# Four-layer conditioned sequence model with edge-conditioned attention over four batches

A Trainium2 kernel in raw Bass, and a series of changes to it. Each change is traced through the code, then its result is given.

The kernel runs three attention layers and one edge-conditioned layer for four batches, with activations held transposed in `xT`. A Python `schedule` builds one list of steps, each with heavy phases (`gv`, `attention`) and light phases (`norm`, `edges`, `mlp`, `layer1` and others), and every compute engine issues its share of each phase by walking that list. PSUM is shared by plan: `S_PLAN` alternates two score banks, `WORK` alternates two work banks, and a producer waits for the reader of the entry two places earlier. Counting semaphores carry the dependencies, also between instructions of one engine, and Pool keeps in `latest` the last value of its `pairsum_ready` and `layer1` signals so that the `memset` of `big` can wait for all of them.

## The inputs

The reference program's inputs, by name, type and shape:

~~~text
x: float32 [4, 256, 128]
cond_1024: float32 [4, 128]
mask_BxSxSx11_ik0: int32 [4, 256, 256, 11]
L0_cond_W_mod: float32 [128, 768]
L0_cond_b_mod: float32 [768]
L0_cond_W_qkv: float32 [128, 3072]
L0_cond_W_out: float32 [1024, 128]
L0_cond_b_out: float32 [128]
L0_cond_W1: float32 [128, 512]
L0_cond_b1: float32 [512]
L0_cond_W2: float32 [512, 128]
L0_cond_b2: float32 [128]
L1_cond_W_self: float32 [128, 256]
L1_cond_b_self: float32 [128]
L1_cond_w_bias: float32 [11]
L1_cond_b_bias: float32 []
L1_cond_Wq: float32 [2, 128, 128]
L1_cond_bq: float32 [2, 128]
L1_cond_Wk: float32 [2, 128, 128]
L1_cond_bk: float32 [2, 128]
L1_cond_Wout: float32 [2, 16, 8, 128]
L1_cond_bout: float32 [2, 128]
L2_cond_ln_g: float32 [128]
L2_cond_ln_b: float32 [128]
L2_cond_Wg: float32 [128, 128]
L2_cond_bg: float32 [128]
L2_cond_Wb: float32 [128, 128]
L2_cond_bb: float32 [128]
L2_cond_Wqkv: float32 [384, 128]
L2_cond_bqkv: float32 [384]
L2_cond_Wp: float32 [128, 128]
L2_cond_bp: float32 [128]
L2_cond_W1: float32 [512, 128]
L2_cond_b1: float32 [512]
L2_cond_W2: float32 [128, 512]
L2_cond_b2: float32 [128]
L3_cond_Wqkv: float32 [128, 384]
L3_cond_Wproj: float32 [128, 128]
L3_cond_bproj: float32 [128]
L3_cond_W1: float32 [128, 512]
L3_cond_b1: float32 [512]
L3_cond_W2: float32 [512, 128]
L3_cond_b2: float32 [128]
L3_cond_g1: float32 [128]
L3_cond_be1: float32 [128]
L3_cond_g2: float32 [128]
L3_cond_be2: float32 [128]
L3_cond_Wada: float32 [128, 768]
L3_cond_bada: float32 [768]
~~~

## The kernel

This version passes the check below. Parts that the changes do not touch are left out, as marked.

~~~python
import math
from contextlib import ExitStack
import concourse.bass as bass
from concourse import mybir
ALU = mybir.AluOpType
ACT = mybir.ActivationFunctionType
AX_X = mybir.AxisListType.X
F32 = mybir.dt.float32
BF16 = mybir.dt.bfloat16
I32 = mybir.dt.int32
B, T, D = 4, 256, 128
ROOMS = 2
H_ROOMS = 3
NT = T // 128
H = 16
DH0 = 64
DH = D // H
FF = 512
FC = FF // 128
NG, NL = 20, 11
NEG = -9000000000000000.0
MASKED = -1.0e30
EPS = 1e-5
# ... lines 24 to 27 left out
VEC_COLS = dict(mods=14, b_out0=1, b2_0=1, b1_0=4, b_self=1, bq1=2, bk1=2, bout1=2,
                ln_g=1, ln_b=1, bq2=1, bk2=1, bp=1, bproj=1, b2_3=1, b1_3=4, g1=1, be1=1, g2=1, be2=1, cond=4)
def columns(widths):
    at, out = 0, {}
    for name, n in widths.items():
        out[name] = (at, at + n)
        at += n
    return out, at
# ... lines 36 to 39 left out
VEC_AT, VEC_N = columns(VEC_COLS)
(SC0A, SH0A, G0A, GB0A, SC0B, SH0B, G0B, GB0B, SC2, SH2, G2, GB2,
 SC3A, SH3A, G3A, GB3A, SC3B, SH3B, G3B, GB3B) = range(20)
MODS = 20
POOLF = ACTF = DVEF = True
GH = 4
GROUPS = H // GH
ST_LAG = GH + 2
PV_LAG = ST_LAG + 2
O_LAG = PV_LAG + 1
STEPS = H + O_LAG + 1
PT_RING = 3
EXP_LN_SET = "natural_log_exp_and_others"
GELU_SET = "gelu_and_others"
PARTS = 3
SLOTS = PARTS * PARTS
HEADS_PER_O = {0: 2, 2: 4, 3: 4}
EXP_SCALE = {0: float(DH0) ** -0.5, 2: 1.0, 3: float(DH) ** -0.5}
L1_UNITS = 2 * NT
L1_LAG = 5
ATTENTIONS = [(layer, b) for layer in (0, 2, 3) for b in range(B)]
HEAVY = [phase for layer, b in ATTENTIONS for phase in ([("gv", b)] if layer == 0 else []) + [("attention", layer, b)]]
def before(layer, b):
    return [("norm", "0a", b)] if layer == 0 else [("norm", f"{layer}a", b), ("qkv", layer, b)]
def after(layer, b):
    return {0: [("norm", "0b", b), ("mlp", 0, b), ("layer1", b)], 2: [("norm", "2b", b)],
            3: [("norm", "3b", b), ("mlp", 3, b)]}[layer]
LIGHT = before(0, 0) + before(0, 1) + [("edges", b) for b in range(B)]
for _n, _a in enumerate(ATTENTIONS):
    LIGHT += before(*ATTENTIONS[_n + ROOMS]) if _n + ROOMS < len(ATTENTIONS) else []
    LIGHT += [("project", *_a)] + after(*_a)
FM_TICK = 4
Y_TICK = 3
TICKS = dict(norm=FM_TICK + 2, edges=8, gv=H // 2 + 2 * NT + 1, attention=2 * STEPS, project=2, mlp=Y_TICK + 2, layer1=7 + L1_UNITS + L1_LAG + 1, qkv=5)
STACK_TICKS = 18
EXTRA = 3
U_BASE = {a: H * n for n, a in enumerate(ATTENTIONS)}
G_BASE = {a: GROUPS * n for n, a in enumerate(ATTENTIONS)}
O_BASE = {a: sum(H // HEADS_PER_O[x[0]] for x in ATTENTIONS[:n]) for n, a in enumerate(ATTENTIONS)}
NORMS = [p for p in LIGHT if p[0] == "norm"]
NORMS_TO_H = [p for p in NORMS if p[1] != "2b"]
X_UPDATES = [p for p in LIGHT if p[0] in ("project", "mlp", "layer1") or p[:2] == ("norm", "2b")]
QKVS = [p for p in LIGHT if p[0] == "qkv"]
MLPS = [p for p in LIGHT if p[0] == "mlp"]
def x_before(phase):
    earlier = [p for p in LIGHT[:LIGHT.index(phase)] if p in X_UPDATES and p[-1] == phase[-1]]
    return X_UPDATES.index(earlier[-1]) + 1 if earlier else 0
def x_after(*phase):
    return X_UPDATES.index(phase) + 1
def h_after(name, b):
    return NORMS_TO_H.index(("norm", name, b)) + 1
def mT_step_of(group):
    return GH * (group + 1) + 1
SCORE_TICKS = 2 * H - 1
def schedule():
    order, ticks, ended = [], {}, {}
    step = 0
    def tick(phase):
        order[-1][phase in LIGHT].append(phase)
        ticks[phase] = ticks.get(phase, 0) + 1
        if ticks[phase] == TICKS[phase[0]]:
            ended[phase] = step
    def can_start(phase):
        name, *args = phase
        if name == "gv":
            return ("norm", "0a", *args) in ended
        if name == "attention":
            layer, b = args
            n = ATTENTIONS.index((layer, b))
            if n >= ROOMS and ("project", *ATTENTIONS[n - ROOMS]) not in ended:
                return False
            return ticks.get(("gv", b), 0) >= 2 if layer == 0 else ended.get(("qkv", layer, b), step) + STACK_TICKS <= step
        if name == "project":
            return ("attention", *args) in ended
        if name == "norm" and args[0] == "0a":
            return args[1] < H_ROOMS or ("attention", 0, args[1] - H_ROOMS) in ended
        if name == "qkv":
            return ticks.get(("attention", *ATTENTIONS[ATTENTIONS.index(tuple(args)) - ROOMS]), 0) > SCORE_TICKS
        return True
    while len(ended) < len(HEAVY) + len(LIGHT):
        order.append(([], []))
        last = None
        for phase in HEAVY:
            if phase not in ended and (phase in ticks or (can_start(phase) and (
                    last is None or last[0] == "gv" or ticks.get(last, 0) > SCORE_TICKS))):
                tick(phase)
            last = phase
        extra = step % EXTRA == 0 and any(p[:2] == ("attention", 0) for p in order[-1][0])
        for _ in range(2 if extra else 1):
            phase = next((p for p in LIGHT if p not in ended), None)
            if phase and (phase in ticks or can_start(phase)):
                tick(phase)
        step += 1
    return order
def walk(phases, light_first=False):
    going = {}
    for heavy, light in SCHEDULE:
        for phase in light + heavy if light_first else heavy + light:
            if phase not in going:
                name, *args = phase
                going[phase] = phases[name](*args) if name in phases else iter(())
            next(going[phase], None)
def mT_step(i):
    return next((g for g in range(GROUPS) if mT_step_of(g) == i), None)
SCHEDULE = schedule()
def s_plan():
    plan = []
    def gv(b):
        for n in range(H // 2):
            plan.append(("G", n, b))
            yield
        for t in range(NT):
            for name in ("V by act", "V by dve"):
                plan.append((name, t, b))
                yield
    def attention(*a):
        for i in range(STEPS):
            if i < H:
                plan.append(("s", U_BASE[a] + i))
            yield
            if mT_step(i) is not None:
                plan.append(("mT", G_BASE[a] + mT_step(i)))
            yield
    walk(dict(gv=gv, attention=attention))
    return plan
S_PLAN = s_plan()
S_BANK_OF = {key: n % 2 for n, key in enumerate(S_PLAN)}
def o_at(layer, i):
    v, n = i - O_LAG, HEADS_PER_O[layer]
    return v // n if 0 <= v < H and v % n == n - 1 else None
def work_plan():
    plan = []
    def norm(name, b):
        plan.append(("tok", name, b))
        for _ in range(FM_TICK):
            yield
        plan.append(("fm", name, b))
        yield
    def project(layer, b):
        plan.append(("proj", layer, b))
        yield
    def mlp(layer, b):
        plan.extend(("ff", layer, c, b) for c in range(2))
        for _ in range(Y_TICK):
            yield
        plan.append(("y", layer, b))
        yield
# ... lines 187 to 206 left out
    def qkv(layer, b):
        plan.extend([("qk", layer, b), ("v", layer, b)])
        yield
    walk(dict(norm=norm, project=project, mlp=mlp, layer1=layer1, qkv=qkv))
    return {key: n for n, key in enumerate(plan)}
WORK = work_plan()
def cond_seq_kernel(nc, x_t, adj, w0, wqk0, w1, w2, w3, wp2, wproj3, vecs, rows, out_t):
    with ExitStack() as ctx:
        def sb(name, shape, dt=F32):
            return ctx.enter_context(nc.sbuf_tensor(name, shape, dt))
        def sem(name):
            return ctx.enter_context(nc.semaphore(name))
# ... lines 219 to 294 left out
        psum = ctx.enter_context(nc.psum_tensor("psum", [128, 8, 512], F32))
        S_BANK, ST_BANK, O_BANK, W_BANK = 0, 2, 4, 6
        scratch = nc.dram_tensor("scratch", [ROOMS, PARTS, 2, D, T], BF16).ap()
# ... lines 298 to 309 left out
        def col(at, name, i=0, n=1):
            return vec[:, VEC_AT[name][0] + i:VEC_AT[name][0] + i + n]
        with nc.Block() as block:
# ... lines 313 to 329 left out
            def _(pool):
                done = [0]
                def step(ins):
                    done[0] += 1
                    ins.then_inc(consts_step, 1)
                    pool.wait_ge(consts_step, done[0])
                nc.gpsimd.memset(wpad[2][:], 0.0).then_inc(pads_zero, 1)
                nc.gpsimd.memset(wpad[3][:], 0.0).then_inc(pads_zero, 1)
                step(nc.gpsimd.memset(ident[:], 0.0))
                step(nc.gpsimd.affine_select(out=ident[:], in_=ident[:], compare_op=ALU.not_equal, fill=1.0, base=0,
                                             pattern=[[-1, 128]], channel_multiplier=1))
                nc.gpsimd.tensor_copy(identb[:], ident[:]).then_inc(consts, 1)
                step(nc.gpsimd.memset(sel[:], 0.0))
                for part in range(2):
                    step(nc.gpsimd.affine_select(out=sel[:], in_=sel[:], compare_op=ALU.not_equal, fill=1.0,
                                                 base=-GH * part, pattern=[[-1, GH], [0, 128]], channel_multiplier=1))
                step(nc.gpsimd.memset(mask_qk[:], 0.0))
                step(nc.gpsimd.memset(mask_kq[:], 0.0))
                step(nc.gpsimd.affine_select(out=mask_qk[:], in_=mask_qk[:], compare_op=ALU.is_ge, fill=MASKED, base=0,
                                             pattern=[[-1, 128]], channel_multiplier=1))
                step(nc.gpsimd.affine_select(out=mask_kq[:], in_=mask_kq[:], compare_op=ALU.is_ge, fill=MASKED, base=0,
                                             pattern=[[1, 128]], channel_multiplier=-1))
                step(nc.gpsimd.memset(mask1[:], 1.0))
                step(nc.gpsimd.affine_select(out=mask1[:], in_=mask1[:], compare_op=ALU.is_ge, fill=0.0, base=0,
                                             pattern=[[-DH, H], [0, NG]], channel_multiplier=1))
                step(nc.gpsimd.affine_select(out=mask1[:], in_=mask1[:], compare_op=ALU.is_ge, fill=0.0, base=DH - 1,
# ... lines 356 to 371 left out
            def _(act):
                act.wait_ge(weights_in, 16 * 16)
                nc.scalar.activation(silu[:, 0, :], col(0, "cond", 0, B), ACT.Exp, scale=-1.0).then_inc(act_exp_c, 1)
                for n in range(4):
                    act.wait_ge(a0_full, n + 1)
                    nc.scalar.copy(a0[:, 4 * n:4 * n + 4, :], psum[:, n % 2, :]).then_inc(a0_free, 1)
            @block.vector
            def _(dve):
                done = [0]
                def step(ins):
                    done[0] += 1
                    ins.then_inc(setup_step, 1)
                    dve.wait_ge(setup_step, done[0])
                dve.wait_ge(weights_in, 16 * 16)
                dve.wait_ge(act_exp_c, 1)
                step(nc.vector.tensor_scalar(silu[:, 1, :], silu[:, 0, :], 1.0, None, ALU.add))
                step(nc.vector.reciprocal(silu[:, 2, :], silu[:, 1, :]))
                nc.vector.tensor_tensor(silu[:, 0, :], silu[:, 2, :], col(0, "cond", 0, B), ALU.mult).then_inc(silu_ready, 1)
                dve.wait_ge(mods_full, 1)
                bm = col(0, "mods", 0, 14)
                step(nc.vector.tensor_tensor(raw[:, :, :], psum[:, 2, 0:14 * B].rearrange("p (c b) -> p c b", b=B),
                                             bm.unsqueeze(2).broadcast_to([128, 14, B]), ALU.add))
                def mod(i):
                    return mods_all[:, i, :]
                def block_mods(base, sc, sh, gate, bias):
                    nc.vector.tensor_scalar(mod(base), raw[:, sc, :], 1.0, None, ALU.add)
                    nc.vector.tensor_copy(mod(base + 1), raw[:, sh, :])
                    nc.vector.tensor_copy(mod(base + 2), raw[:, gate, :])
                    step(nc.vector.tensor_scalar(mod(base + 3), raw[:, gate, :], bias, None, ALU.mult))
                block_mods(SC0A, 1, 0, 2, col(0, "b_out0"))
                block_mods(SC0B, 4, 3, 5, col(0, "b2_0"))
                block_mods(SC3A, 7, 6, 8, col(0, "bproj"))
                block_mods(SC3B, 10, 9, 11, col(0, "b2_3"))
                for sc, g, be in ((SC3A, "g1", "be1"), (SC3B, "g2", "be2")):
                    step(nc.vector.scalar_tensor_tensor(out=mod(sc + 1), in0=mod(sc), scalar=col(0, be), in1=mod(sc + 1),
                                                        op0=ALU.mult, op1=ALU.add))
                    step(nc.vector.tensor_scalar(mod(sc), mod(sc), col(0, g), None, ALU.mult))
                nc.vector.tensor_scalar(mod(SC2), raw[:, 12, :], col(0, "ln_g"), None, ALU.mult)
                nc.vector.scalar_tensor_tensor(out=mod(SH2), in0=raw[:, 12, :], scalar=col(0, "ln_b"), in1=raw[:, 13, :],
                                               op0=ALU.mult, op1=ALU.add)
                step(nc.vector.memset(mod(G2), 1.0))
                step(nc.vector.tensor_scalar(mod(GB2), mod(G2), col(0, "bp"), None, ALU.mult))
                nc.vector.tensor_scalar(bq1s[:], col(0, "bq1", 0, 2), float(DH) ** -0.5, None, ALU.mult)
                nc.vector.tensor_tensor(bout1[:], col(0, "bout1", 0), col(0, "bout1", 1), ALU.add)
# ... lines 416 to 480 left out
        adjw_ready = sem("adjw_ready")
        cond_step = sem("cond_step")
        nz_ready = sem("nz_ready")
        sf_ready = sem("sf_ready")
# ... lines 485 to 490 left out
        amax_ready = sem("amax_ready")
        aff_shifted = sem("aff_shifted")
        aff_exp = sem("aff_exp")
        asum_ready = sem("asum_ready")
# ... lines 495 to 499 left out
        def slot(key):
            return WORK[key] % 2
        def bank(key):
            return psum[:, W_BANK + slot(key), :]
        def wait_full(eng, key):
            eng.wait_ge(work_full[slot(key)], WORK[key] // 2 + 1)
        read_by = {}
        in_order = list(WORK)
        def wait_free(pe, key):
            if WORK[key] >= 2:
                signal, value = read_by[in_order[WORK[key] - 2]]
                pe.wait_ge(signal, value)
        def s_bank(*key):
            return psum[:, S_BANK + S_BANK_OF[key], :]
        def wait_s_bank_free(pe, *key):
            at = S_PLAN.index(key)
            if at >= 2:
                kind, n, *b = S_PLAN[at - 2]
                reader, of_batch = {"s": (max_done, 0), "mT": (mT_ready, 0), "G": (g_ready, H // 2),
                                    "V by act": (v_by_act, NT), "V by dve": (v_by_dve, NT)}[kind]
                pe.wait_ge(reader, n + 1 + (of_batch * b[0] if b else 0))
        def mod(i, b):
            return mods_all[:, i, b:b + 1]
        with nc.Block() as block:
            @block.sync
            def _(sp):
                for b in range(B):
                    sp.dma_start(xT[:, b, :], x_t[b]).then_inc(x_loaded[b], 16)
                for b in range(B):
                    if b >= ROOMS:
                        sp.wait_ge(cond_step, 7 * (b - ROOMS) + 4)
                    for n in range(NT):
                        nodes = slice(n * 128, (n + 1) * 128)
# ... lines 533 to 559 left out
            def _(pool):
                zeros = [0]
                latest = {}
                def attention(layer, b):
                    q0 = 128 if layer == 3 else 0
                    for i in range(STEPS):
                        yield
                        if 0 <= i - ST_LAG < H:
                            u = U_BASE[layer, b] + i - ST_LAG
                            pool.wait_ge(pt_ready, u + 1)
                            if u >= 2:
                                pool.wait_ge(pt_used, u - 1)
                            nc.gpsimd.tensor_tensor(pairsum[:, u % 2, q0:T], pt[:, u % PT_RING, q0:T],
                                                    pt[:, u % PT_RING, T:2 * T - q0], ALU.add
                                                    ).then_inc(pairsum_ready, 1)
                            latest[pairsum_ready] = u + 1
                        n = i - H - ST_LAG
                        if layer == 0 and b >= B - ROOMS and n >= 0:
                            for signal, value in latest.items():
                                pool.wait_ge(signal, value)
                            if n == 0:
                                pool.wait_ge(st_full, U_BASE[layer, b] + H)
                            nc.gpsimd.memset(big[64:128, b % ROOMS, n * H * T // 4:(n + 1) * H * T // 4], 0.0
                                             ).then_inc(stack_zero, 1)
                            zeros[0] += 1
                            pool.wait_ge(stack_zero, zeros[0])
                        yield
                def layer1(b):
                    first = L1_UNITS * b
                    for _ in range(7):
                        yield
                    for i in range(L1_UNITS + 4):
                        if i < L1_UNITS:
                            pool.wait_ge(aff_masked, first + i + 1)
                            if i == 0:
                                pool.wait_ge(cond_step, 7 * (b + 1))
                            t, d = i // 2, i % 2
                            bias = bias1[:, b, d, t * NG:(t + 1) * NG].unsqueeze(1).broadcast_to([128, H, NG])
                            nc.gpsimd.tensor_tensor(aff[:, i], aff[:, i], bias, ALU.add).then_inc(aff_biased, 1)
                            latest[aff_biased] = first + i + 1
                        w = i - 1
                        if 0 <= w < L1_UNITS:
                            pool.wait_ge(amax_ready, first + w + 1)
                            pool.wait_ge(aff_biased, first + w + 1)
                            nc.gpsimd.tensor_tensor(aff[:, w], aff[:, w],
                                                    amax[:, w, :].unsqueeze(2).broadcast_to([128, H, NG]),
                                                    ALU.subtract).then_inc(aff_shifted, 1)
                            latest[aff_shifted] = first + w + 1
                        w = i - 3
                        if 0 <= w < L1_UNITS:
                            pool.wait_ge(arec_ready, first + w + 1)
                            if w >= 2:
                                wait_full(pool, ("wT", w - 2, b))
                            nc.gpsimd.tensor_tensor(wgt[:, w % 2, :, 0:NG], aff[:, w],
                                                    arec[:, w, :].unsqueeze(2).broadcast_to([128, H, NG]),
                                                    ALU.mult).then_inc(wgt_ready, 1)
                            latest[wgt_ready] = first + w + 1
                        yield
                walk(dict(attention=attention, layer1=layer1), light_first=POOLF)
            @block.scalar
            def _(act):
                def norm(name, b):
                    n = NORMS.index(("norm", name, b))
                    yield
                    yield
                    act.wait_ge(mv_ready, NT * (n + 1))
                    nc.scalar.activation(lnv[:], mv[:, :, 1], ACT.Ln, bias=eps[:, 0:1]
                                         ).then_inc(lnv_ready, 1)
                    act.wait_ge(lnv_ready, n + 1)
                    nc.scalar.activation(rstd[:], lnv[:], ACT.Exp, scale=-0.5).then_inc(rstd_ready, 1)
                def gv(b):
                    act.wait_ge(h_ready, h_after("0a", b))
                    nc.scalar.copy(hTb[:, b % H_ROOMS], hT0[:, b % H_ROOMS]).then_inc(hb_ready, 1)
                    for n in range(H // 2):
                        yield
                        act.wait_ge(g_ready, H // 2 * b + n + 1)
                        nc.scalar.copy(gTb[:, b % ROOMS, 2 * n:2 * n + 2], gT[:, b % ROOMS, 2 * n:2 * n + 2]
                                       ).then_inc(gb_ready, 1)
                    for t in range(NT):
                        if b >= ROOMS:
                            act.wait_ge(pt_used, U_BASE[0, b - ROOMS] + H)
                        act.wait_ge(v_full, 2 * (NT * b + t) + 1)
                        nc.scalar.copy(v0[:, b % ROOMS, t, 0:512], s_bank("V by act", t, b)).then_inc(v_by_act, 1)
                        yield
                        yield
                def attention(layer, b):
                    width = NT * T if layer != 3 else T + 128
                    for i in range(STEPS):
                        yield
                        g = mT_step(i)
                        if g is not None:
                            at = G_BASE[layer, b] + g
                            act.wait_ge(mT_full, at + 1)
                            nc.scalar.copy(mT[:, at % 2, :], s_bank("mT", at)[:, 0:T // 2].bitcast(BF16)
                                           ).then_inc(mT_ready, 1)
                        if 0 <= i - ST_LAG < H:
                            u = U_BASE[layer, b] + i - ST_LAG
                            act.wait_ge(st_full, u + 1)
                            if u >= PT_RING:
                                act.wait_ge(pt_used, u - PT_RING + 1)
                            nc.scalar.activation(pt[:, u % PT_RING, 0:width], psum[:, ST_BANK + u % 2, 0:width],
                                                 ACT.Exp, scale=EXP_SCALE[layer]).then_inc(pt_ready, 1)
                        o = o_at(layer, i)
                        if o is not None:
                            o += O_BASE[layer, b]
                            act.wait_ge(pt_used, U_BASE[layer, b] + i - O_LAG + 1)
                            if o >= 2:
                                act.wait_ge(o_done, o - 1)
                            nc.scalar.activation(rden[:, o % 2, :], psum[:, O_BANK + o % 2, T:2 * T],
                                                 ACT.Ln).then_inc(lnsum_ready, 1)
                            act.wait_ge(lnsum_ready, o + 1)
                            nc.scalar.activation(rden[:, o % 2, :], rden[:, o % 2, :], ACT.Exp, scale=-1.0,
                                                 bias=(lnd if layer == 2 else zero)[:, 0:1]).then_inc(rden_ready, 1)
                        yield
                def mlp(layer, b):
                    yield
                    nc.scalar.preload_act_table_set(GELU_SET)
                    for c in range(FC):
                        key = ("ff", layer, c // 2, b)
                        wait_full(act, key)
                        done = FC * MLPS.index(("mlp", layer, b)) + c + 1
                        nc.scalar.activation(ff[:, c, :], bank(key)[:, (c % 2) * T:(c % 2 + 1) * T], ACT.Gelu,
                                             bias=col(0, "b1_0" if layer == 0 else "b1_3", c)
                                             ).then_inc(ff_ready, 1)
                        read_by[key] = (ff_ready, done)
                    nc.scalar.preload_act_table_set(EXP_LN_SET)
                def layer1(b):
                    first = L1_UNITS * b
                    for _ in range(3):
                        yield
# ... lines 690 to 703 left out
                    for i in range(L1_UNITS + 4):
                        w = i - 2
                        if 0 <= w < L1_UNITS:
                            act.wait_ge(aff_shifted, first + w + 1)
                            nc.scalar.activation(aff[:, w], aff[:, w], ACT.Exp).then_inc(aff_exp, 1)
                        w = i - 4
                        if 0 <= w < L1_UNITS:
# ... lines 711 to 714 left out
                            nc.scalar.copy(wT[:, w % 2, :], bank(key)).then_inc(wT_ready, 1)
                            read_by[key] = (wT_ready, first + w + 1)
                        yield
                def qkv(layer, b):
# ... lines 719 to 734 left out
                nc.scalar.preload_act_table_set(EXP_LN_SET)
                walk(dict(norm=norm, gv=gv, attention=attention, mlp=mlp, layer1=layer1, qkv=qkv), light_first=ACTF)
            @block.vector
            def _(dve):
                xbs = [0]
                xb_at = [0] * B
                def residual(b, x_updates, gb):
                    if x_updates:
                        dve.wait_ge(x_ready, x_updates)
                    else:
                        dve.wait_ge(x_loaded[b], 16)
                    xbs[0] += 1
                    xb_at[b] = xbs[0]
                    nc.vector.tensor_scalar(xb[:, b], xT[:, b], mod(gb, b), None, ALU.add).then_inc(xb_ready, 1)
                def gated(key, b, gate, x_updates):
                    wait_full(dve, key)
                    dve.wait_ge(xb_ready, xb_at[b])
                    nc.vector.scalar_tensor_tensor(out=xT[:, b], in0=bank(key)[:, 0:T], scalar=mod(gate, b),
                                                   in1=xb[:, b], op0=ALU.mult, op1=ALU.add
                                                   ).then_inc(x_ready, 1)
                    read_by[key] = (x_ready, x_updates)
                def norm(name, b):
# ... lines 757 to 777 left out
                    residual(b, x_before(("norm", name, b)), gb)
                    for _ in range(FM_TICK - 2):
                        yield
                    wait_full(dve, fm)
# ... lines 782 to 787 left out
                    else:
                        if name == "0a" and b >= H_ROOMS:
                            dve.wait_ge(st_full, U_BASE[0, b - H_ROOMS] + H)
                        nc.vector.tensor_scalar(hT0[:, b % H_ROOMS] if name == "0a" else hL[:], bank(fm)[:, 0:T],
# ... lines 792 to 795 left out
                def gv(b):
                    for n in range(H // 2):
                        if b >= ROOMS and n == 0:
                            dve.wait_ge(st_full, U_BASE[0, b - ROOMS] + H)
                        dve.wait_ge(g_full, H // 2 * b + n + 1)
# ... lines 801 to 803 left out
                    for t in range(NT):
# ... lines 805 to 809 left out
                        yield
                def attention(layer, b):
                    for i in range(STEPS):
                        if i < H:
                            u = U_BASE[layer, b] + i
                            at = G_BASE[layer, b] + i // GH
                            g, j = at % 2, i % GH
                            bk = s_bank("s", u)
                            dve.wait_ge(s_full, u + 1)
                            if layer == 3:
                                nc.vector.tensor_reduce(negm[:, g, 0, j:j + 1], bk[:, 0:128], AX_X, ALU.max,
                                                        negate=True)
                                ins = nc.vector.tensor_reduce(negm[:, g, 1, j:j + 1], bk[:, 128:384], AX_X,
                                                              ALU.max, negate=True)
                            else:
                                ins = nc.vector.tensor_reduce(negm[:, g, :, j], bk.rearrange("p (q k) -> p q k", q=NT),
                                                              AX_X, ALU.max, negate=True)
                            ins.then_inc(max_done, 1)
                            if j == GH - 1:
                                dve.wait_ge(max_done, u + 1)
                                if at >= 2:
                                    dve.wait_ge(mT_full, at - 1)
                                hi, lo = m2[:, g, :, 0:GH], m2[:, g, :, GH:2 * GH]
                                nc.vector.tensor_copy(hi, negm[:, g]).then_inc(negm_hi, 1)
                                dve.wait_ge(negm_hi, at + 1)
                                nc.vector.tensor_tensor(lo, negm[:, g], hi, ALU.subtract).then_inc(m2_ready, 1)
                        yield
                        o = o_at(layer, i)
                        if o is not None:
                            c = o
                            o += O_BASE[layer, b]
                            dve.wait_ge(rden_ready, o + 1)
                            nc.vector.tensor_tensor(oT[:, b % ROOMS, c, :], psum[:, O_BANK + o % 2, 0:T],
                                                    rden[:, o % 2, :], ALU.mult).then_inc(o_done, 1)
                        yield
                def project(layer, b):
                    yield
                    gated(("proj", layer, b), b, {0: G0A, 2: G2, 3: G3A}[layer], x_after("project", layer, b))
                def mlp(layer, b):
                    for _ in range(Y_TICK + 1):
                        yield
                    gated(("y", layer, b), b, {0: G0B, 3: G3B}[layer], x_after("mlp", layer, b))
                def edges(b):
                    adj_m = [adj_s[:, b % ROOMS, d].rearrange("p i (m l) -> p (i m) l", l=NL) for d in range(2)]
                    wb = wbias[:, 0:NL].unsqueeze(1).broadcast_to([128, NT * NG, NL])
                    dve.wait_ge(adj_loaded[b], 16 * 2 * NT)
                    if b:
                        dve.wait_ge(cond_step, 7 * b)
                    for d in range(2):
                        yield
                        nc.vector.tensor_tensor(adj_w[:, d], adj_m[d], wb, ALU.mult).then_inc(adjw_ready, 1)
                    for d in range(2):
                        yield
                        nc.vector.tensor_reduce(cond1[:, d], adj_m[d], AX_X, ALU.add).then_inc(cond_step, 1)
                    for d in range(2):
                        yield
                        dve.wait_ge(adjw_ready, 2 * b + d + 1)
                        nc.vector.tensor_reduce(vb1[:, d], adj_w[:, d], AX_X, ALU.add).then_inc(cond_step, 1)
                    yield
                    dve.wait_ge(cond_step, 7 * b + 4)
                    nc.vector.tensor_scalar(keep1[:, b], cond1[:], 0.0, None, ALU.is_gt).then_inc(cond_step, 1)
                    dve.wait_ge(cond_step, 7 * b + 5)
                    nc.vector.tensor_scalar(cond1[:], keep1[:, b], 1.0, -NEG, ALU.subtract, ALU.mult
                                            ).then_inc(cond_step, 1)
                    dve.wait_ge(cond_step, 7 * b + 6)
                    nc.vector.scalar_tensor_tensor(out=bias1[:, b], in0=vb1[:], scalar=wbias[:, NL:NL + 1],
                                                   in1=cond1[:], op0=ALU.add, op1=ALU.add
                                                   ).then_inc(cond_step, 1)
                    yield
                def layer1(b):
                    first = L1_UNITS * b
                    yield
                    wait_full(dve, ("nz", b))
# ... lines 883 to 911 left out
                    for i in range(L1_UNITS + L1_LAG):
                        w = i - 5
                        if 0 <= w < L1_UNITS:
# ... lines 915 to 918 left out
                            if w:
                                dve.wait_ge(y1_sum, first + w)
                            nc.vector.tensor_tensor(sfb[:, t * 128:(t + 1) * 128], bank(key)[:, 0:128],
                                                    sfb[:, t * 128:(t + 1) * 128], ALU.add).then_inc(y1_sum, 1)
                            read_by[key] = (y1_sum, first + w + 1)
                        if i < L1_UNITS:
                            t, d = i // 2, i % 2
                            wait_full(dve, ("s1", i, b))
                            keep = keep1[:, b, d, t * NG:(t + 1) * NG].unsqueeze(1).broadcast_to([128, H, NG])
                            nc.vector.tensor_tensor(aff[:, i], bank(("s1", i, b))[:, 0:H * NG].rearrange(
                                "p (h m) -> p h m", h=H), keep, ALU.mult).then_inc(aff_masked, 1)
                            read_by["s1", i, b] = (aff_masked, first + i + 1)
                        w = i - 1
                        if 0 <= w < L1_UNITS:
                            dve.wait_ge(aff_biased, first + w + 1)
                            nc.vector.tensor_reduce(amax[:, w, :], aff[:, w], AX_X, ALU.max).then_inc(amax_ready, 1)
                        w = i - 2
                        if 0 <= w < L1_UNITS:
                            dve.wait_ge(aff_exp, first + w + 1)
                            nc.vector.tensor_reduce(asum[:, w, :], aff[:, w], AX_X, ALU.add).then_inc(asum_ready, 1)
                            dve.wait_ge(asum_ready, first + w + 1)
                            nc.vector.reciprocal(arec[:, w, :], asum[:, w, :]).then_inc(arec_ready, 1)
                        yield
                    dve.wait_ge(y1_sum, first + L1_UNITS)
                    nc.vector.scalar_tensor_tensor(out=xT[:, b], in0=sfb[:], scalar=0.0, in1=xT[:, b],
                                                   op0=ALU.max, op1=ALU.add).then_inc(x_ready, 1)
                def qkv(layer, b):
# ... lines 946 to 972 left out
                    nc.vector.tensor_tensor(parts[:, b % ROOMS, 2], rest[:, b % ROOMS], parts[:, b % ROOMS, 1], ALU.subtract
                                            ).then_inc(part3_ready, 1)
                walk(dict(norm=norm, gv=gv, attention=attention, project=project, mlp=mlp, edges=edges,
                          layer1=layer1, qkv=qkv), light_first=DVEF)
            @block.tensor
            def _(pe):
                def done(ins, key):
                    ins.then_inc(work_full[slot(key)], 1)
                def norm(name, b):
# ... lines 982 to 991 left out
                    done(ins, key)
                    for _ in range(FM_TICK):
                        yield
                    key = ("fm", name, b)
# ... lines 996 to 1001 left out
                def gv(b):
# ... lines 1003 to 1010 left out
                    for t in range(NT):
                        for n, key in enumerate((("V by act", t, b), ("V by dve", t, b))):
# ... lines 1013 to 1016 left out
                            yield
                def attention(layer, b):
                    hpo = HEADS_PER_O[layer]
                    if layer != 0:
# ... lines 1021 to 1043 left out
                    def shift_rows(g):
                        wait_s_bank_free(pe, "mT", g_base + g)
                        pe.wait_ge(m2_ready, g_base + g + 1)
                        dst = s_bank("mT", g_base + g)[:, 0:T // 2].bitcast(BF16)
                        for q in range(NT):
                            ins = nc.tensor.transpose(dst[:, q * 128:(q + 1) * 128], m2[:, (g_base + g) % 2, q, :],
                                                      identb[:])
                        ins.then_inc(mT_full, 1)
# ... lines 1052 to 1075 left out
                    def values(h):
# ... lines 1077 to 1080 left out
                        at = m * (h % hpo)
                        if h == 0 and layer == 0:
                            pe.wait_ge(v_by_act, NT * (b + 1))
                            pe.wait_ge(v_by_dve, NT * (b + 1))
# ... lines 1085 to 1116 left out
                def project(layer, b):
                    chunks = H // HEADS_PER_O[layer]
                    key = ("proj", layer, b)
                    wait_free(pe, key)
                    pe.wait_ge(o_done, O_BASE[layer, b] + chunks)
                    w = (w0s[:, W0_AT["out"][0]:W0_AT["out"][1]].rearrange("p (c n) -> p c n", c=8) if layer == 0
                         else wpad[layer])
                    for c in range(chunks):
                        ins = nc.tensor.matmul(bank(key)[:, 0:T], w[:, c, :], oT[:, b % ROOMS, c, :],
                                               start=(c == 0), stop=(c == chunks - 1))
                    done(ins, key)
                    yield
# ... lines 1129 to 1149 left out
                def layer1(b):
                    first = L1_UNITS * b
                    def w1(name, d=0):
                        at = W1_AT[name][0] + d * D
                        return w1s[:, at:at + D]
# ... lines 1155 to 1190 left out
                    for i in range(L1_UNITS + L1_LAG):
                        w = i - 5
                        if 0 <= w < L1_UNITS:
                            key, d = ("y1", w, b), w % 2
                            wait_free(pe, key)
                            pe.wait_ge(wT_ready, first + w + 1)
                            if w == 0:
                                pe.wait_ge(vbd_ready, 2 * (b + 1))
# ... lines 1199 to 1213 left out
                        if 0 <= w < L1_UNITS:
                            key = ("wT", w, b)
                            wait_free(pe, key)
                            pe.wait_ge(wgt_ready, first + w + 1)
                            for c in range(4):
                                ins = nc.tensor.transpose(bank(key)[:, c * 128:(c + 1) * 128],
# ... lines 1220 to 1240 left out
def kernel(**inputs):
# ... lines 1242 to 1245 left out
    def pack(*blocks):
        return np.ascontiguousarray(np.concatenate(blocks, axis=1))
    def heads_out(w):
        c = w.shape[0] // 128
        return w.reshape(c, 128, w.shape[1]).transpose(1, 0, 2).reshape(128, c * w.shape[1])
    def vcols(*vectors):
        return [v.reshape(-1, 128).T for v in vectors]
# ... lines 1253 to 1281 left out
    for name, v in arrays.items():
        arrays[name] = v = np.ascontiguousarray(v)
        args[name] = nc.dram_tensor(name, v.shape, mybir.dt.from_np(v.dtype), kind="ExternalInput").ap()
    out_t = nc.dram_tensor("out_t", (B, D, T), F32, kind="ExternalOutput").ap()
# ... lines 1286 to 1289 left out
~~~

## The check

Each version is built for the chip and then run in the instruction-level simulator with its race detector on. The run must end, and the outputs must be finite and agree with the reference within bounds. A version can fail by a data race (a PSUM bank conflict among them), a semaphore race, a deadlock, NaN or inf, wrong values, a read of memory that it has not written, or a refusal by the build. The simulator fills memory that was never written with NaN and refuses most reads of bytes that still belong to an earlier tile.

## Change 1, to the kernel above

~~~diff
--- before.py
+++ after.py
@@ -68,11 +68,11 @@
 for _n, _a in enumerate(ATTENTIONS):
     LIGHT += before(*ATTENTIONS[_n + ROOMS]) if _n + ROOMS < len(ATTENTIONS) else []
     LIGHT += [("project", *_a)] + after(*_a)
-FM_TICK = 4
-Y_TICK = 3
+FM_TICK = 6
+Y_TICK = 2
 TICKS = dict(norm=FM_TICK + 2, edges=8, gv=H // 2 + 2 * NT + 1, attention=2 * STEPS, project=2, mlp=Y_TICK + 2, layer1=7 + L1_UNITS + L1_LAG + 1, qkv=5)
 STACK_TICKS = 18
-EXTRA = 3
+LIGHT_TICKS = 1
 U_BASE = {a: H * n for n, a in enumerate(ATTENTIONS)}
 G_BASE = {a: GROUPS * n for n, a in enumerate(ATTENTIONS)}
 O_BASE = {a: sum(H // HEADS_PER_O[x[0]] for x in ATTENTIONS[:n]) for n, a in enumerate(ATTENTIONS)}
@@ -124,8 +124,7 @@
                     last is None or last[0] == "gv" or ticks.get(last, 0) > SCORE_TICKS))):
                 tick(phase)
             last = phase
-        extra = step % EXTRA == 0 and any(p[:2] == ("attention", 0) for p in order[-1][0])
-        for _ in range(2 if extra else 1):
+        for _ in range(LIGHT_TICKS):
             phase = next((p for p in LIGHT if p not in ended), None)
             if phase and (phase in ticks or can_start(phase)):
                 tick(phase)
@@ -641,17 +640,16 @@
                         act.wait_ge(v_full, 2 * (NT * b + t) + 1)
                         nc.scalar.copy(v0[:, b % ROOMS, t, 0:512], s_bank("V by act", t, b)).then_inc(v_by_act, 1)
                         yield
-                        yield
                 def attention(layer, b):
                     width = NT * T if layer != 3 else T + 128
                     for i in range(STEPS):
-                        yield
                         g = mT_step(i)
                         if g is not None:
                             at = G_BASE[layer, b] + g
                             act.wait_ge(mT_full, at + 1)
                             nc.scalar.copy(mT[:, at % 2, :], s_bank("mT", at)[:, 0:T // 2].bitcast(BF16)
                                            ).then_inc(mT_ready, 1)
+                        yield
                         if 0 <= i - ST_LAG < H:
                             u = U_BASE[layer, b] + i - ST_LAG
                             act.wait_ge(st_full, u + 1)
@@ -853,8 +851,6 @@
                     adj_m = [adj_s[:, b % ROOMS, d].rearrange("p i (m l) -> p (i m) l", l=NL) for d in range(2)]
                     wb = wbias[:, 0:NL].unsqueeze(1).broadcast_to([128, NT * NG, NL])
                     dve.wait_ge(adj_loaded[b], 16 * 2 * NT)
-                    if b:
-                        dve.wait_ge(cond_step, 7 * b)
                     for d in range(2):
                         yield
                         nc.vector.tensor_tensor(adj_w[:, d], adj_m[d], wb, ALU.mult).then_inc(adjw_ready, 1)
~~~

The change sets `FM_TICK` to 6 and `Y_TICK` to 2, gives light phases one tick per step, shifts ScalarE's `gv` and `mT` copies against their yields, and drops the `cond_step` wait opening `edges`. Two things are to be checked: whether ScalarE's earlier waits on `mT_full` and `v_full` close no cycle with TensorE, and whether `cond1` and `vb1` are rewritten only after the previous batch's reads.

In batch 0 `S_PLAN` reads "V by act" 0, "V by dve" 0, "s" 4, "V by act" 1, "V by dve" 1, "s" 5, "mT" 0. ScalarE copies t = 0 at `gv` tick 9 and t = 1 now at tick 10; the entry of t = 1 has tick 11. `wait_s_bank_free` looks two entries back: "s" 4 needs `v_by_act` 1, already ahead on ScalarE, and "V by act" 1 needs `v_by_dve` 1. The `mT` copy moves to tick 2i + 1. "mT" 0 needs `v_by_dve` 2, and "mT" 3, two entries behind G 3 of batch 1, needs `g_ready` 12. Those are VectorE counts, and in the printed lines what VectorE waits for from ScalarE ahead of them, `rden_ready`, is issued at earlier ticks, so no circle returns to ScalarE.

`norm` lasts 8 ticks, so `attention(0, 0)` starts at step 9 and `edges` at 16, 24, 32 and 40. `bias1` is issued at steps 23, 31 and 39; `cond1` is rewritten at 27, 35 and 43, `vb1` two steps later. In each `bias1` step the heavy tick then takes head 7, 11 or 15, where `j == GH - 1`, and waits for `max_done` 8, 12 or 16. That reduction stands behind `bias1`, and the Trainium skill's PSUM page calls VectorE's queue strict FIFO, so both reads are over.

Verdict: it passes the check.

Result: the version passed the check.

## Change 2, on top of change 1

~~~diff
--- before.py
+++ after.py
@@ -68,8 +68,8 @@
 for _n, _a in enumerate(ATTENTIONS):
     LIGHT += before(*ATTENTIONS[_n + ROOMS]) if _n + ROOMS < len(ATTENTIONS) else []
     LIGHT += [("project", *_a)] + after(*_a)
-FM_TICK = 6
-Y_TICK = 2
+FM_TICK = 4
+Y_TICK = 3
 TICKS = dict(norm=FM_TICK + 2, edges=8, gv=H // 2 + 2 * NT + 1, attention=2 * STEPS, project=2, mlp=Y_TICK + 2, layer1=7 + L1_UNITS + L1_LAG + 1, qkv=5)
 STACK_TICKS = 18
 LIGHT_TICKS = 1
@@ -640,16 +640,17 @@
                         act.wait_ge(v_full, 2 * (NT * b + t) + 1)
                         nc.scalar.copy(v0[:, b % ROOMS, t, 0:512], s_bank("V by act", t, b)).then_inc(v_by_act, 1)
                         yield
+                        yield
                 def attention(layer, b):
                     width = NT * T if layer != 3 else T + 128
                     for i in range(STEPS):
+                        yield
                         g = mT_step(i)
                         if g is not None:
                             at = G_BASE[layer, b] + g
                             act.wait_ge(mT_full, at + 1)
                             nc.scalar.copy(mT[:, at % 2, :], s_bank("mT", at)[:, 0:T // 2].bitcast(BF16)
                                            ).then_inc(mT_ready, 1)
-                        yield
                         if 0 <= i - ST_LAG < H:
                             u = U_BASE[layer, b] + i - ST_LAG
                             act.wait_ge(st_full, u + 1)
~~~

The change returns `FM_TICK` to 4 and `Y_TICK` to 3, and puts back ScalarE's second yield in `gv` and the yield before the `mT` copy, keeping one light tick per step. Two things are to be checked: whether ScalarE's copies follow the bank order in `S_PLAN` without a cycle of waits, and whether `edges` rewrites `cond1` and `vb1` only after the previous batch's `bias1` instruction has read them.

ScalarE's `gv` copies `v0` at ticks 9 and 11, the ticks at which `s_plan` lists "V by act" 0 and 1, and its `mT` copy runs at tick 2i + 2, where `s_plan` lists "mT". In batch 0 the entries run "V by act" 0, "V by dve" 0, "s" 4, "V by act" 1, "V by dve" 1, "s" 5, "mT" 0, "s" 6, "s" 7. Two entries back, "s" 4 needs `v_by_act` 1, "s" 5 needs `v_by_act` 2 and "s" 7 needs `mT_ready` 1. Each of these copies waits only for an entry that precedes the one it releases, so the waits run forward through the plan.

`norm` lasts 6 ticks: `attention(0, 0)` starts at step 7 and `edges` at 12, 20, 28 and 36. `bias1` is issued at steps 19, 27 and 35. Two steps later, at 21, 29 and 37, VectorE reduces heads 7, 11 and 15, where `j == GH - 1`, and waits for `max_done` 8, 12 and 16, each from a reduction queued behind `bias1`. `cond1` is rewritten at 23, 31 and 39 and `vb1` from 25, 33 and 41, so both reads are finished first.

Verdict: it passes the check.

Result: the version passed the check.

## Change 3, to the kernel above

~~~diff
--- before.py
+++ after.py
@@ -68,11 +68,11 @@
 for _n, _a in enumerate(ATTENTIONS):
     LIGHT += before(*ATTENTIONS[_n + ROOMS]) if _n + ROOMS < len(ATTENTIONS) else []
     LIGHT += [("project", *_a)] + after(*_a)
-FM_TICK = 4
+FM_TICK = 6
 Y_TICK = 3
 TICKS = dict(norm=FM_TICK + 2, edges=8, gv=H // 2 + 2 * NT + 1, attention=2 * STEPS, project=2, mlp=Y_TICK + 2, layer1=7 + L1_UNITS + L1_LAG + 1, qkv=5)
 STACK_TICKS = 18
-EXTRA = 3
+EXTRA = 4
 U_BASE = {a: H * n for n, a in enumerate(ATTENTIONS)}
 G_BASE = {a: GROUPS * n for n, a in enumerate(ATTENTIONS)}
 O_BASE = {a: sum(H // HEADS_PER_O[x[0]] for x in ATTENTIONS[:n]) for n, a in enumerate(ATTENTIONS)}
@@ -853,8 +853,6 @@
                     adj_m = [adj_s[:, b % ROOMS, d].rearrange("p i (m l) -> p (i m) l", l=NL) for d in range(2)]
                     wb = wbias[:, 0:NL].unsqueeze(1).broadcast_to([128, NT * NG, NL])
                     dve.wait_ge(adj_loaded[b], 16 * 2 * NT)
-                    if b:
-                        dve.wait_ge(cond_step, 7 * b)
                     for d in range(2):
                         yield
                         nc.vector.tensor_tensor(adj_w[:, d], adj_m[d], wb, ALU.mult).then_inc(adjw_ready, 1)
~~~

The change raises `FM_TICK` to 6 and `EXTRA` to 4, and removes the wait on `cond_step` with which `edges` begins for later batches. Two things are to be checked: whether `cond1`, `vb1` and `adj_w` are rewritten only after the previous batch's instructions have read them, and whether the engine orders built from the new `SCHEDULE` contain no cycle of waits through `S_PLAN` and `WORK`.

`adj_w` is last read by the `vb1` reductions, and `dve.wait_ge(cond_step, 7 * b + 4)` covers those. `cond1` and `vb1` are last read by the `bias1` instruction, which raises `cond_step` to 7(b + 1); the removed line was the wait for that value.

With `EXTRA` 4, `bias1` of batch 2 is issued at step 33 and batch 3 reduces into `cond1[:, 0]` at step 36. Between them VectorE waits for `s_full` 13, `adj_loaded[3]`, `rden_ready` 2 and `s_full` 14. Score 13 takes the bank of score 11 (`max_done` 12), the load waited for `cond_step` 11, and `rden_ready` 2 belongs to heads 2 and 3. All precede `cond_step` 21. Heads 12 and 13 have j = 0 and 1, so the `max_done` wait is not reached. The write of `cond1` is unordered after its read.

Five VectorE instructions lie between. `WORK` keeps `LIGHT`'s order, one light phase being open at a time.

Verdict: it fails with a data race.

Result: the version failed with a data race.

~~~text
RaceCondition: Single-core race (core 0)
WRITE(cond1) without proper synchronization with prior op READ(cond1) which is DVE instruction #103, but this WRITE is only synchronized with DVE instructions through #102.
Prior Instruction I-2809 : DVE TensorScalarPtr wait:S[cond_step]>=20 out=[dt.float32@bias1_set+160:[[320, 128], [1, 80]]] in=[dt.float32@vb1_set:[[80, 128], [1, 80]], dt.float32@wbias_set+11:[[12, 128], [1, 1]], dt.float32@cond1_set:[[80, 128], [1, 80]]] op0=AluOpType.add reverse0=False op1=AluOpType.add reverse1=False apply_transpose=False is_tensor_scalar_addr=False is_scalar_tensor_tensor=True is_tensor_tensor_scan=False negate_second_output=False  update:S[cond_step]++1
[cut]
~~~

## Change 4, to the kernel above

~~~diff
--- before.py
+++ after.py
@@ -68,11 +68,11 @@
 for _n, _a in enumerate(ATTENTIONS):
     LIGHT += before(*ATTENTIONS[_n + ROOMS]) if _n + ROOMS < len(ATTENTIONS) else []
     LIGHT += [("project", *_a)] + after(*_a)
-FM_TICK = 4
-Y_TICK = 3
+FM_TICK = 5
+Y_TICK = 2
 TICKS = dict(norm=FM_TICK + 2, edges=8, gv=H // 2 + 2 * NT + 1, attention=2 * STEPS, project=2, mlp=Y_TICK + 2, layer1=7 + L1_UNITS + L1_LAG + 1, qkv=5)
 STACK_TICKS = 18
-EXTRA = 3
+EXTRA = 2
 U_BASE = {a: H * n for n, a in enumerate(ATTENTIONS)}
 G_BASE = {a: GROUPS * n for n, a in enumerate(ATTENTIONS)}
 O_BASE = {a: sum(H // HEADS_PER_O[x[0]] for x in ATTENTIONS[:n]) for n, a in enumerate(ATTENTIONS)}
~~~

The change sets `FM_TICK` to 5, `Y_TICK` to 2 and `EXTRA` to 2, so light phases get a second tick on every other step during layer 0 attention. Two things are to be checked: whether two light ticks in one step leave no cycle of waits between engines, and whether Pool's `layer1` instructions are ordered by `latest` before the `memset` of `big` at their new positions.

Each light tick takes `next((p for p in LIGHT if p not in ended), None)`, so one light phase is open at a time and `WORK` keeps the order of `LIGHT`. The `gv` phases start at steps 7, 39, 71 and 103, the last three at tick 32 of the attention before, so heavy ticks alone order layer 0 in `S_PLAN`. Waits point back within a phase: `ff` at `mlp` tick 1, `Gelu` at 2, `y` at 3; in `layer1`, Pool's subtract of unit w waits for VectorE's `amax`, which waits for Pool's add of w, one iteration earlier. Step 22 holds `edges(1)` tick 8 and `edges(2)` tick 1, whose wait for `cond_step` 14 finds every increment ahead in VectorE's queue.

`attention(0, 2)` starts at step 72 and issues its `memset`s at ticks 46 to 52, steps 117 to 123. `layer1(1)` ended at step 110, and at the first `memset` `latest` holds `pairsum_ready` 48 and 8 for `aff_biased`, `aff_shifted` and `wgt_ready`; Pool waits for all four. For `attention(0, 3)` the `memset`s start at step 149 and `layer1(2)` ended at 142, with 12 in those three entries.

Verdict: it passes the check.

Result: the version passed the check.

## Change 5, on top of change 1

~~~diff
--- before.py
+++ after.py
@@ -603,7 +603,6 @@
                             nc.gpsimd.tensor_tensor(aff[:, w], aff[:, w],
                                                     amax[:, w, :].unsqueeze(2).broadcast_to([128, H, NG]),
                                                     ALU.subtract).then_inc(aff_shifted, 1)
-                            latest[aff_shifted] = first + w + 1
                         w = i - 3
                         if 0 <= w < L1_UNITS:
                             pool.wait_ge(arec_ready, first + w + 1)
@@ -640,16 +639,17 @@
                         act.wait_ge(v_full, 2 * (NT * b + t) + 1)
                         nc.scalar.copy(v0[:, b % ROOMS, t, 0:512], s_bank("V by act", t, b)).then_inc(v_by_act, 1)
                         yield
+                        yield
                 def attention(layer, b):
                     width = NT * T if layer != 3 else T + 128
                     for i in range(STEPS):
+                        yield
                         g = mT_step(i)
                         if g is not None:
                             at = G_BASE[layer, b] + g
                             act.wait_ge(mT_full, at + 1)
                             nc.scalar.copy(mT[:, at % 2, :], s_bank("mT", at)[:, 0:T // 2].bitcast(BF16)
                                            ).then_inc(mT_ready, 1)
-                        yield
                         if 0 <= i - ST_LAG < H:
                             u = U_BASE[layer, b] + i - ST_LAG
                             act.wait_ge(st_full, u + 1)
~~~

The change stops recording `aff_shifted` in the Pool queue's `latest`, and restores ScalarE's second yield in `gv` and the yield before the `mT` copy. Two things are to be checked: whether every Pool instruction that must finish before the `memset` of `big` is covered by the signals left in `latest`, and whether ScalarE's waits on `v_full` and `mT_full` agree with TensorE's order in `S_PLAN`.

`layer1` on Pool issues, per iteration i, the add of unit i, the subtract of unit i - 1 and the multiply of unit i - 3, with iteration i at tick 8 + i. `attention(0, 2)` starts at step 73, so its body 24, with n = 2, falls at tick 50, step 122. `layer1(1)` starts at step 113, so i = 2 falls at tick 10, also step 122. Pool walks light phases first: the add raises `aff_biased` to 7, the subtract on `aff[:, 1]` raises `aff_shifted` to 6, and `w = i - 3` is -1, so no multiply follows.

The `memset` of `big[64:128, ...]` is next. It waits for the signals in `latest`: `pairsum_ready`, `aff_biased` 7 and `wgt_ready` 4, all raised by instructions ahead of the subtract. Q7 cores do not wait for one another between Pool instructions. With cores counted from an instruction's first partition, as the race detector counts them, core 0 can begin partitions 64–79 of the `memset`, which starts at 64, while core 4 still writes them for the subtract, so the two writes are unordered.

ScalarE's copies are sound: `v0` at `gv` ticks 9 and 11 and `mT` at tick 2i + 2, the ticks of their `S_PLAN` entries.

Verdict: it fails with a data race.

Result: the version failed with a data race.

~~~text
RaceCondition: Serialization hazard (Pool instruction with Q7 core 4 writing SBUF partitions 64-79 then Pool instruction with Q7 core 0 writing SBUF partitions 64-79): the earlier instruction is Pool instruction #101 and engine Pool is only synchronized with Pool instructions through #100 when the current instruction issues; two Q7 cores both reading, or both writing, the same 16 SBUF partitions at the same time can corrupt data and hang the Pool engine (seen on trn2 hardware). Make the Pool engine wait for the earlier instruction's completion before it issues the current one.
Earlier instruction:
[cut]
~~~

## Change 6, on top of change 1

~~~diff
--- before.py
+++ after.py
@@ -68,7 +68,7 @@
 for _n, _a in enumerate(ATTENTIONS):
     LIGHT += before(*ATTENTIONS[_n + ROOMS]) if _n + ROOMS < len(ATTENTIONS) else []
     LIGHT += [("project", *_a)] + after(*_a)
-FM_TICK = 6
+FM_TICK = 5
 Y_TICK = 2
 TICKS = dict(norm=FM_TICK + 2, edges=8, gv=H // 2 + 2 * NT + 1, attention=2 * STEPS, project=2, mlp=Y_TICK + 2, layer1=7 + L1_UNITS + L1_LAG + 1, qkv=5)
 STACK_TICKS = 18
@@ -640,16 +640,17 @@
                         act.wait_ge(v_full, 2 * (NT * b + t) + 1)
                         nc.scalar.copy(v0[:, b % ROOMS, t, 0:512], s_bank("V by act", t, b)).then_inc(v_by_act, 1)
                         yield
+                        yield
                 def attention(layer, b):
                     width = NT * T if layer != 3 else T + 128
                     for i in range(STEPS):
+                        yield
                         g = mT_step(i)
                         if g is not None:
                             at = G_BASE[layer, b] + g
                             act.wait_ge(mT_full, at + 1)
                             nc.scalar.copy(mT[:, at % 2, :], s_bank("mT", at)[:, 0:T // 2].bitcast(BF16)
                                            ).then_inc(mT_ready, 1)
-                        yield
                         if 0 <= i - ST_LAG < H:
                             u = U_BASE[layer, b] + i - ST_LAG
                             act.wait_ge(st_full, u + 1)
~~~

The change lowers `FM_TICK` from 6 to 5 and restores ScalarE's second yield in `gv` and the yield before the `mT` copy. Two things are to be checked: whether ScalarE's waits on `v_full` and `mT_full` agree with TensorE's bank order in the rebuilt `S_PLAN`, and whether Pool's `memset` of `big` is ordered by `latest` after the `layer1` instructions that now precede it.

ScalarE copies `v0` at `gv` ticks 9 and 11, the ticks of "V by act" 0 and 1 in `s_plan`; for batch 1 the waits are `v_full` 5 and 7. `gv(1)` starts at tick 32 of `attention(0, 0)`, so the entries around "mT" 3 run G 3, "s" 17, "mT" 3, G 4, G 5. "mT" 3 needs `g_ready` 12 and G 5 needs `mT_ready` 4. ScalarE copies "mT" 3 at tick 36, the tick of its entry, and then takes `g_ready` 12, which "mT" 3 itself already required. Each of these waits names an earlier entry.

At step 117 Pool runs `layer1(1)` with i = 1: the add raises `aff_biased` to 6 and the subtract `aff_shifted` to 5. Tick 46 of `attention(0, 2)` follows with the first `memset`. `latest` holds both values, `wgt_ready` 4 and `pairsum_ready` 48, so even the subtract just issued is awaited.

With `norm` at 7 ticks, `bias1` is issued at steps 21, 29 and 37. VectorE waits for `max_done` 8, 12 and 16 one step later, and `cond1` is rewritten at 25, 33 and 41.

Verdict: it passes the check.

Result: the version passed the check.
